# Embedding-row gather buffering: one landing slot per tile and unit, and the handshake between the Pool gathers and the TensorE transposes

A Trainium2 kernel in raw Bass, reviewed for correctness before it was run.

## The reference

~~~python
import numpy as np
import jax
import jax.numpy as jnp
def _softmax(x, axis=-1):
    return jax.nn.softmax(x, axis=axis)
def _gelu(x):
    return jax.nn.gelu(x, approximate=True)
def _silu(x):
    return jax.nn.silu(x)
def _sigmoid(x):
    return jax.nn.sigmoid(x)
def _layernorm(x, axis=-1, eps=1e-05):
    m = jnp.mean(x, axis=axis, keepdims=True)
    v = jnp.var(x, axis=axis, keepdims=True)
    return (x - m) / jnp.sqrt(v + eps)
def _scatter_add(tgt, idx, src, axis=0):
    return tgt.at[idx].add(src)
def _segment_sum(src, seg, n):
    return jax.ops.segment_sum(src, seg, n)
kernel_name = 'mk_dlrm_tower_d1_rec_r8_90fccf'
def setup_inputs(seed: int=0):
    np.random.seed(seed)
    _w = jnp.asarray
    def _rec_inputs():
        import jax
        import jax.numpy as jnp
        _tk = jax.random.key(seed)
        ids = jnp.stack([jax.random.randint(jax.random.fold_in(_tk, 200 + f), (512,), 0, v, jnp.int32) for f, v in enumerate([1250, 1000, 1250, 1250, 12500, 1250, 125000, 1000, 12500, 1250, 1250, 1250, 12500, 1000, 12500, 12500, 1000, 12500, 1250, 1000, 1250, 1000, 12500, 1000, 1250, 1000])], axis=1)
        tbl_0 = 0.05 * jax.random.normal(jax.random.fold_in(_tk, 500 + 0), (1250, 128), jnp.float32)
        tbl_1 = 0.05 * jax.random.normal(jax.random.fold_in(_tk, 500 + 1), (1000, 128), jnp.float32)
        tbl_2 = 0.05 * jax.random.normal(jax.random.fold_in(_tk, 500 + 2), (1250, 128), jnp.float32)
        tbl_3 = 0.05 * jax.random.normal(jax.random.fold_in(_tk, 500 + 3), (1250, 128), jnp.float32)
        tbl_4 = 0.05 * jax.random.normal(jax.random.fold_in(_tk, 500 + 4), (12500, 128), jnp.float32)
        tbl_5 = 0.05 * jax.random.normal(jax.random.fold_in(_tk, 500 + 5), (1250, 128), jnp.float32)
        tbl_6 = 0.05 * jax.random.normal(jax.random.fold_in(_tk, 500 + 6), (125000, 128), jnp.float32)
        tbl_7 = 0.05 * jax.random.normal(jax.random.fold_in(_tk, 500 + 7), (1000, 128), jnp.float32)
        tbl_8 = 0.05 * jax.random.normal(jax.random.fold_in(_tk, 500 + 8), (12500, 128), jnp.float32)
        tbl_9 = 0.05 * jax.random.normal(jax.random.fold_in(_tk, 500 + 9), (1250, 128), jnp.float32)
        tbl_10 = 0.05 * jax.random.normal(jax.random.fold_in(_tk, 500 + 10), (1250, 128), jnp.float32)
        tbl_11 = 0.05 * jax.random.normal(jax.random.fold_in(_tk, 500 + 11), (1250, 128), jnp.float32)
        tbl_12 = 0.05 * jax.random.normal(jax.random.fold_in(_tk, 500 + 12), (12500, 128), jnp.float32)
        tbl_13 = 0.05 * jax.random.normal(jax.random.fold_in(_tk, 500 + 13), (1000, 128), jnp.float32)
        tbl_14 = 0.05 * jax.random.normal(jax.random.fold_in(_tk, 500 + 14), (12500, 128), jnp.float32)
        tbl_15 = 0.05 * jax.random.normal(jax.random.fold_in(_tk, 500 + 15), (12500, 128), jnp.float32)
        tbl_16 = 0.05 * jax.random.normal(jax.random.fold_in(_tk, 500 + 16), (1000, 128), jnp.float32)
        tbl_17 = 0.05 * jax.random.normal(jax.random.fold_in(_tk, 500 + 17), (12500, 128), jnp.float32)
        tbl_18 = 0.05 * jax.random.normal(jax.random.fold_in(_tk, 500 + 18), (1250, 128), jnp.float32)
        tbl_19 = 0.05 * jax.random.normal(jax.random.fold_in(_tk, 500 + 19), (1000, 128), jnp.float32)
        tbl_20 = 0.05 * jax.random.normal(jax.random.fold_in(_tk, 500 + 20), (1250, 128), jnp.float32)
        tbl_21 = 0.05 * jax.random.normal(jax.random.fold_in(_tk, 500 + 21), (1000, 128), jnp.float32)
        tbl_22 = 0.05 * jax.random.normal(jax.random.fold_in(_tk, 500 + 22), (12500, 128), jnp.float32)
        tbl_23 = 0.05 * jax.random.normal(jax.random.fold_in(_tk, 500 + 23), (1000, 128), jnp.float32)
        tbl_24 = 0.05 * jax.random.normal(jax.random.fold_in(_tk, 500 + 24), (1250, 128), jnp.float32)
        tbl_25 = 0.05 * jax.random.normal(jax.random.fold_in(_tk, 500 + 25), (1000, 128), jnp.float32)
        _rk = jax.random.fold_in(_tk, 7)
        r_dense_features = -0.000520686 + 1.00062 * jax.random.normal(jax.random.fold_in(_rk, 101), (512, 128), jnp.float32)
        W_top1 = 0.0405887 * jax.random.normal(jax.random.fold_in(_tk, 801), (607, 512), jnp.float32)
        W_top2 = 0.0441942 * jax.random.normal(jax.random.fold_in(_tk, 802), (512, 256), jnp.float32)
        W_top3 = 0.0625 * jax.random.normal(jax.random.fold_in(_tk, 803), (256, 1), jnp.float32)
        b_top1 = jnp.zeros((512,), jnp.float32)
        b_top2 = jnp.zeros((256,), jnp.float32)
        return (r_dense_features, ids, tbl_0, tbl_1, tbl_2, tbl_3, tbl_4, tbl_5, tbl_6, tbl_7, tbl_8, tbl_9, tbl_10, tbl_11, tbl_12, tbl_13, tbl_14, tbl_15, tbl_16, tbl_17, tbl_18, tbl_19, tbl_20, tbl_21, tbl_22, tbl_23, tbl_24, tbl_25, W_top1, b_top1, W_top2, b_top2, W_top3)
    r_dense_features, ids, tbl_0, tbl_1, tbl_2, tbl_3, tbl_4, tbl_5, tbl_6, tbl_7, tbl_8, tbl_9, tbl_10, tbl_11, tbl_12, tbl_13, tbl_14, tbl_15, tbl_16, tbl_17, tbl_18, tbl_19, tbl_20, tbl_21, tbl_22, tbl_23, tbl_24, tbl_25, W_top1, b_top1, W_top2, b_top2, W_top3 = _rec_inputs()
    def _L0_rec_setup():
        import jax, jax.numpy as jnp
        import numpy as np
        NUM_SPARSE = 26
        EMBED_DIM = 128
        BATCH = 2048
        key = jax.random.key(seed)
        k1, k2 = jax.random.split(key)
        dense_features = jax.random.normal(k1, (BATCH, EMBED_DIM), dtype=jnp.float32)
        sparse_features = jax.random.normal(k2, (BATCH, NUM_SPARSE, EMBED_DIM), dtype=jnp.float32)
        return {'dense_features': dense_features, 'sparse_features': sparse_features}
    _L0_rec_all = _L0_rec_setup()
    _L0_rec_in = {k: v for k, v in _L0_rec_all.items() if k in ()}
    del _L0_rec_all
    return {'r_dense_features': r_dense_features, 'ids': ids, 'tbl_0': tbl_0, 'tbl_1': tbl_1, 'tbl_2': tbl_2, 'tbl_3': tbl_3, 'tbl_4': tbl_4, 'tbl_5': tbl_5, 'tbl_6': tbl_6, 'tbl_7': tbl_7, 'tbl_8': tbl_8, 'tbl_9': tbl_9, 'tbl_10': tbl_10, 'tbl_11': tbl_11, 'tbl_12': tbl_12, 'tbl_13': tbl_13, 'tbl_14': tbl_14, 'tbl_15': tbl_15, 'tbl_16': tbl_16, 'tbl_17': tbl_17, 'tbl_18': tbl_18, 'tbl_19': tbl_19, 'tbl_20': tbl_20, 'tbl_21': tbl_21, 'tbl_22': tbl_22, 'tbl_23': tbl_23, 'tbl_24': tbl_24, 'tbl_25': tbl_25, 'W_top1': W_top1, 'b_top1': b_top1, 'W_top2': W_top2, 'b_top2': b_top2, 'W_top3': W_top3}
def reference(r_dense_features, ids, tbl_0, tbl_1, tbl_2, tbl_3, tbl_4, tbl_5, tbl_6, tbl_7, tbl_8, tbl_9, tbl_10, tbl_11, tbl_12, tbl_13, tbl_14, tbl_15, tbl_16, tbl_17, tbl_18, tbl_19, tbl_20, tbl_21, tbl_22, tbl_23, tbl_24, tbl_25, W_top1, b_top1, W_top2, b_top2, W_top3):
    import jax
    import jax.numpy as jnp
    def _L0_rec_ref(dense_features, sparse_features):
        import jax, jax.numpy as jnp
        import numpy as np
        NUM_SPARSE = 26
        EMBED_DIM = 128
        BATCH = 2048
        F = NUM_SPARSE + 1
        combined = jnp.concatenate([dense_features[:, None, :], sparse_features], axis=1)
        interactions = jnp.einsum('bfd,bgd->bfg', combined, combined)
        iu, ju = jnp.triu_indices(F, k=1)
        interactions_flat = interactions[:, iu, ju]
        return jnp.concatenate([dense_features, interactions_flat], axis=1)
    e = jnp.stack([tbl_0[ids[:, 0]], tbl_1[ids[:, 1]], tbl_2[ids[:, 2]], tbl_3[ids[:, 3]], tbl_4[ids[:, 4]], tbl_5[ids[:, 5]], tbl_6[ids[:, 6]], tbl_7[ids[:, 7]], tbl_8[ids[:, 8]], tbl_9[ids[:, 9]], tbl_10[ids[:, 10]], tbl_11[ids[:, 11]], tbl_12[ids[:, 12]], tbl_13[ids[:, 13]], tbl_14[ids[:, 14]], tbl_15[ids[:, 15]], tbl_16[ids[:, 16]], tbl_17[ids[:, 17]], tbl_18[ids[:, 18]], tbl_19[ids[:, 19]], tbl_20[ids[:, 20]], tbl_21[ids[:, 21]], tbl_22[ids[:, 22]], tbl_23[ids[:, 23]], tbl_24[ids[:, 24]], tbl_25[ids[:, 25]]], axis=1)
    z = _L0_rec_ref(r_dense_features, e)
    z = z.reshape(z.shape[0], -1)
    h = jnp.concatenate([z, r_dense_features], axis=1)
    h = jnp.maximum(h @ W_top1 + b_top1, 0.0)
    h = jnp.maximum(h @ W_top2 + b_top2, 0.0)
    y = h @ W_top3
    return y
_drawn_inputs = setup_inputs
def setup_inputs(seed=0):
    import zlib
    import numpy as np
    out = dict(_drawn_inputs(seed))
    spreads = {'b_top1': (0.0, 0.1), 'b_top2': (0.0, 0.1)}
    factors = {}
    for name, (base, spread) in spreads.items():
        noise = np.random.default_rng([zlib.crc32(name.encode()), seed]).standard_normal(out[name].shape)
        drawn = base * np.exp(spread * noise) if base else spread * noise
        out[name] = jnp.asarray(drawn.astype(out[name].dtype))
    for name, factor in factors.items():
        out[name] = (out[name] * factor).astype(out[name].dtype)
    return out
~~~

## The kernel before

This version passed the check below.

~~~python
from contextlib import ExitStack
import numpy as np
import concourse.bass as bass
from concourse import mybir
F32 = mybir.dt.float32
F32R = mybir.dt.float32r
I32 = mybir.dt.int32
ALU = mybir.AluOpType
ACT = mybir.ActivationFunctionType
TABLES = 26
FEATURES = TABLES + 1
SLOTS = 32
COLUMNS = 14
PAIR_PARTS = 4
HOT = (1, 7, 13, 16, 19, 21)
GATHERED = tuple(i for i in range(TABLES) if i not in HOT)
GATHERS = len(GATHERED) // 2
GROUPS = tuple(range(min(4, GATHERS - n)) for n in range(0, GATHERS, 4))
EARLY = (2, 4)
FEATURE_OF = (0, *(1 + i for i in HOT), *(1 + i for i in GATHERED))
def pair_places():
    for k in range(4):
        for g in range(SLOTS):
            for i in range(PAIR_PARTS):
                c = 4 * i + k
                if g >= FEATURES or c >= COLUMNS:
                    yield 32 * k + g, i, None, False
                elif c + 1 <= g <= c + 13:
                    yield 32 * k + g, i, (c, g), False
                elif c + 14 < FEATURES and g != c + 14:
                    yield 32 * k + g, i, (min(g, c + 14), max(g, c + 14)), True
                else:
                    yield 32 * k + g, i, None, False
def dlrm_program(nc, ids, table_starts, gathered_tables, hot_ids, hot_tables, dense, w_dense, w_pairs, w2, columns,
                 late_rows, y):
    batch, dim = dense.shape
    P = 128
    tiles, units, unit = batch // P, 2, 64
    hidden1, hidden2 = w_pairs.shape[2], w2.shape[1]
    n1, n2 = hidden1 // P, hidden2 // P
    quads = 8
    halves = unit // 4 // quads
    n_hot = len(HOT)
    hot_rows = [next(r for r in range(P, 0, -1) if table.shape[0] % r == 0) for table in hot_tables]
    hot_parts = [table.shape[0] // r for table, r in zip(hot_tables, hot_rows)]
    max_parts = max(hot_parts)
    n_groups = len(GROUPS)
    ring = 6
    hot_list = [(n, c) for n in range(n_hot) for c in range(hot_parts[n])]
    act_share = [i for i, (n, c) in enumerate(hot_list) if c % 4 == 3]
    assert halves == 2 and n_groups == 3 and hidden1 == 512 and 1 + n_hot + 2 * GATHERS == FEATURES
    with ExitStack() as ctx:
        def sbuf(name, shape, dt=F32):
            return ctx.enter_context(nc.sbuf_tensor(name, shape, dt))
        def psum(name, shape):
            return ctx.enter_context(nc.psum_tensor(name, shape, F32))
        def sem(name):
            return ctx.enter_context(nc.semaphore(name))
        ids_sb = sbuf("ids_sb", [P, tiles * units, GATHERS], I32)
        starts_sb = sbuf("starts_sb", [P, GATHERS], I32)
        row_at = sbuf("row_at", [P, tiles * units, GATHERS], I32)
        rows = sbuf("rows", [P, units, GATHERS, dim])
        dense_rows = sbuf("dense_rows", [P, tiles, dim])
        whole_t = sbuf("whole_t", [P, 1 + n_hot, batch])
        features_t = sbuf("features_t", [P, P, SLOTS])
        pairs = sbuf("pairs", [P, PAIR_PARTS, P])
        late_sb = sbuf("late_sb", [P, PAIR_PARTS], I32)
        w_pairs_sb = sbuf("w_pairs_sb", [P, PAIR_PARTS, hidden1])
        w_dense_sb = sbuf("w_dense_sb", [P, 2, hidden1])
        w_dense_sum = sbuf("w_dense_sum", [P, hidden1])
        w2_sb = sbuf("w2_sb", [P, n1, hidden2])
        columns_sb = sbuf("columns_sb", [P, n1 + n2 + n2])
        b1_sb, b2_sb, w3_sb = columns_sb[:, 0:n1], columns_sb[:, n1:n1 + n2], columns_sb[:, n1 + n2:n1 + 2 * n2]
        hidden1_t = sbuf("hidden1_t", [P, n1, P])
        hidden2_t = sbuf("hidden2_t", [P, n2, P])
        y_row = sbuf("y_row", [1, batch])
        ident = sbuf("ident", [P, P])
        row_ids = sbuf("row_ids", [P, n_hot, max_parts])
        hot_ids_sb = sbuf("hot_ids_sb", [P, n_hot, batch], I32)
        table_sb = sbuf("table_sb", [P, n_hot, max_parts * dim])
        table_hi = sbuf("table_hi", [P, 2, max_parts * dim], F32R)
        table_lo = sbuf("table_lo", [P, 2, max_parts * dim], F32R)
        distance = sbuf("distance", [P, batch])
        one_hot = sbuf("one_hot", [P, ring, batch], F32R)
        turn_ps = psum("turn_ps", [P, 3, 512])
        gram_ps = psum("gram_ps", [P, 2, quads, P])
        dense_ps = psum("dense_ps", [P, 512])
        ids_in, dense_in, rows_found = sem("ids_in"), sem("dense_in"), sem("rows_found")
        hot_in = [sem(f"hot_in{n}") for n in range(n_hot)]
        weights_in = sem("weights_in")
        w_dense_summed, start_zeroed = sem("w_dense_summed"), sem("start_zeroed")
        ident_zeroed, ident_made, row_ids_made = sem("ident_zeroed"), sem("ident_made"), sem("row_ids_made")
        hi_made, lo_made, distance_made = sem("hi_made"), sem("lo_made"), sem("distance_made")
        one_hot_dve, one_hot_act = sem("one_hot_dve"), sem("one_hot_act")
        one_hot_used, whole_made, dense_turned = sem("one_hot_used"), sem("whole_made"), sem("dense_turned")
        rows_in = [[sem(f"rows_in{u}{n}") for n in range(n_groups)] for u in range(units)]
        turned = [[sem(f"turned{u}{n}") for n in range(n_groups)] for u in range(units)]
        placed_act, placed_dve, whole_placed = sem("placed_act"), sem("placed_dve"), sem("whole_placed")
        gram_done, pairs_plain, pairs_whole = sem("gram_done"), sem("pairs_plain"), sem("pairs_whole")
        layer1_done, layer1_out = sem("layer1_done"), sem("layer1_out")
        layer2_done, layer2_out = sem("layer2_done"), sem("layer2_out")
        layer3_done, y_out, y_stored = sem("layer3_done"), sem("y_out"), sem("y_stored")
        n_weight_loads = 5
        act_groups, dve_groups = range(0, n_groups, 2), range(1, n_groups, 2)
        slots = features_t[:, :, :].rearrange("p b s -> p s b")
        def wait_placed(engine, t, u, n):
            if n in act_groups:
                engine.wait_ge(placed_act, (t * units + u) * len(act_groups) + n // 2 + 1)
            else:
                engine.wait_ge(placed_dve, (t * units + u) * len(dve_groups) + n // 2 + 1)
        def place(copy, u, n):
            slot = 1 + n_hot + 8 * n
            count = 2 * len(GROUPS[n])
            src = turn_ps[:, n, 0:count * unit].rearrange("p (s b) -> p s b", b=unit)
            return copy(slots[:, slot:slot + count, u * unit:(u + 1) * unit], src)
        def pair_block(u, half, j, k, first, count):
            at = FEATURES * j + first + k
            src = gram_ps[32 * j:32 * j + 32, half, :, at:at + 4 * (count - 1) + 1:4].rearrange("p q i -> p i q")
            b = u * unit + half * quads * 4 + j
            return pairs[32 * k:32 * k + 32, 0:count, b:b + 4 * (quads - 1) + 1:4], src
        def hot_bank(n):
            return gram_ps[:, n % 2, 0:4, :].rearrange("p q c -> p (q c)")
        layer1_at = [dense_ps[:, m * P:(m + 1) * P] for m in range(n1)]
        layer2_at = [dense_ps[:, m * P:(m + 1) * P] for m in range(n2)]
        layer3_at = dense_ps[0:1, n2 * P:(n2 + 1) * P]
        last_layer1_at = [layer1_at[0], layer1_at[1], turn_ps[:, 0, 0:P], turn_ps[:, 0, P:2 * P]]
        last_layer2_at = [turn_ps[:, 1 + m, 0:P] for m in range(n2)]
        last_layer3_at = gram_ps[0:1, 0, 0, :]
        y_line = y.rearrange("(o b) c -> o (b c)", o=1)
        with nc.Block() as block:
            @block.sync
            def _(sp):
                sp.dma_start(ids_sb[:, :, :], ids).then_inc(ids_in, 16)
                sp.dma_start(starts_sb[:, :], table_starts).then_inc(ids_in, 16)
                for n, table in enumerate(hot_tables):
                    sp.dma_start(hot_ids_sb[:, n, :], hot_ids[n:n + 1, :].broadcast_to([P, batch])).then_inc(hot_in[n], 16)
                    if n > 0:
                        sp.dma_start(table_sb[0:hot_rows[n], n, 0:hot_parts[n] * dim],
                                     table.rearrange("(p c) d -> p (c d)", c=hot_parts[n])).then_inc(hot_in[n], 16)
                sp.dma_start(late_sb[:, :], late_rows).then_inc(weights_in, 16)
                sp.dma_start(w_dense_sb[:, :, :], w_dense.rearrange("c p n -> p c n")).then_inc(weights_in, 16)
                sp.dma_start(w_pairs_sb[:, :, :], w_pairs).then_inc(weights_in, 16)
                sp.dma_start(w2_sb[:, :, :], w2.rearrange("(c p) n -> p c n", p=P)).then_inc(weights_in, 16)
                with sp.Fori(0, tiles) as t:
                    sp.wait_ge(y_out, t + 1)
                    sp.dma_start(y_line[:, bass.ds(t * P, P)], y_row[0:1, bass.ds(t * P, P)]).then_inc(y_stored, 16)
                sp.wait_ge(y_stored, 16 * tiles)
            @block.gpsimd
            def _(pool):
                nc.gpsimd.memset(ident[:, :], 0.0).then_inc(ident_zeroed, 1)
                for n in range(n_hot):
                    nc.gpsimd.iota(row_ids[:, n, 0:hot_parts[n]], pattern=[[1, hot_parts[n]]], base=0,
                                   channel_multiplier=hot_parts[n], allow_small_or_imprecise_dtypes=True).then_inc(row_ids_made, 1)
                pool.wait_ge(ident_zeroed, 1)
                nc.gpsimd.affine_select(out=ident[:, :], in_=ident[:, :], compare_op=ALU.not_equal, fill=1.0,
                                        base=0, pattern=[[-1, P]], channel_multiplier=1).then_inc(ident_made, 1)
                pool.wait_ge(rows_found, 1)
                for t in range(tiles):
                    for u in range(units):
                        for n, group in enumerate(GROUPS):
                            if t >= 1:
                                pool.wait_ge(turned[u][n], t)
                            for m in group:
                                at = t * units + u
                                pool.indirect_dma_start(rows[:, u, 4 * n + m, :], None, gathered_tables,
                                                        bass.IndirectOffsetOnAxis(ap=row_at[:, at, 4 * n + m:4 * n + m + 1], axis=0)
                                                        ).then_inc(rows_in[u][n], 16)
            @block.scalar
            def _(act):
                act.dma_start(table_sb[0:hot_rows[0], 0, 0:hot_parts[0] * dim],
                              hot_tables[0].rearrange("(p c) d -> p (c d)", c=hot_parts[0])).then_inc(hot_in[0], 16)
                act.dma_start(dense_rows[:, :, :], dense.rearrange("(t p) d -> p t d", p=P)).then_inc(dense_in, 16)
                act.dma_start(columns_sb[:, :], columns).then_inc(weights_in, 16)
                def place_groups(t, u):
                    if t >= 1:
                        act.wait_ge(gram_done, ((t - 1) * units + u + 1) * halves)
                    for n in act_groups:
                        act.wait_ge(turned[u][n], t + 1)
                        place(act.copy, u, n).then_inc(placed_act, 1)
                def one_hot_part(i):
                    n, c = hot_list[i]
                    r = hot_rows[n]
                    if i >= ring:
                        act.wait_ge(one_hot_used, i - ring + 1)
                    if act_share.index(i) >= 1:
                        act.wait_ge(one_hot_act, act_share.index(i))
                    nc.scalar.activation(distance[0:r, :], hot_ids_sb[0:r, n, :], ACT.Abs, scale=-1.0,
                                         bias=row_ids[0:r, n, c:c + 1]).then_inc(distance_made, 1)
                    act.wait_ge(distance_made, act_share.index(i) + 1)
                    nc.scalar.activation(one_hot[0:r, i % ring, :], distance[0:r, :], ACT.Relu, scale=-1.0,
                                         bias=1.0).then_inc(one_hot_act, 1)
                act.wait_ge(row_ids_made, n_hot)
                for n in range(n_hot):
                    act.wait_ge(hot_in[n], 32)
                    if n >= 2:
                        act.wait_ge(one_hot_used, sum(hot_parts[:n - 1]))
                    r, c = hot_rows[n], hot_parts[n] * dim
                    nc.scalar.activation(table_hi[0:r, n % 2, 0:c], table_sb[0:r, n, 0:c], ACT.Copy).then_inc(hi_made, 1)
                    if n == 0:
                        act.wait_ge(dense_turned, 1)
                        nc.scalar.activation(whole_t[:, 0, :], turn_ps[:, 0, :], ACT.Copy).then_inc(whole_made, 1)
                    if n >= 2:
                        nc.scalar.activation(whole_t[:, n - 1, :], hot_bank(n - 2), ACT.Copy).then_inc(whole_made, 1)
                    if n - 1 in EARLY:
                        act.wait_ge(start_zeroed, 2)
                        place_groups(0, EARLY.index(n - 1))
                    for i in act_share:
                        if hot_list[i][0] == n:
                            one_hot_part(i)
                for n in range(n_hot - 2, n_hot):
                    act.wait_ge(one_hot_used, sum(hot_parts[:n + 1]))
                    nc.scalar.activation(whole_t[:, n + 1, :], hot_bank(n), ACT.Copy).then_inc(whole_made, 1)
                act.wait_ge(weights_in, 16 * n_weight_loads)
                def plain_pairs(t, u):
                    for half in range(halves):
                        act.wait_ge(gram_done, (t * units + u) * halves + half + 1)
                        for j in range(4):
                            for k in range(4):
                                last = act.copy(*pair_block(u, half, j, k, 0, len(range(k, COLUMNS, 4))))
                            last.then_inc(pairs_plain, 1)
                def layer1_relu(t, at, one_bank):
                    for m in range(n1):
                        if one_bank and m == 0:
                            act.wait_ge(layer1_done, 2 * t + 2)
                        if not one_bank and m % 2 == 0:
                            act.wait_ge(layer1_done, 2 * t + m // 2 + 1)
                        nc.scalar.activation(hidden1_t[:, m, :], at[m], ACT.Relu, bias=b1_sb[:, m:m + 1]).then_inc(layer1_out, 1)
                def layer2_relu(t, at):
                    act.wait_ge(layer2_done, t + 1)
                    for m in range(n2):
                        nc.scalar.activation(hidden2_t[:, m, :], at[m], ACT.Relu, bias=b2_sb[:, m:m + 1]).then_inc(layer2_out, 1)
                def results(t, at, own):
                    act.wait_ge(layer3_done, t + 1)
                    nc.scalar.activation(y_row[0:1, own], at, ACT.Copy).then_inc(y_out, 1)
                for t in range(tiles):
                    last = t == tiles - 1
                    plain_pairs(t, 0)
                    if t >= 1:
                        if last:
                            layer2_relu(t - 1, layer2_at)
                        place_groups(t, 1)
                        if not last:
                            layer2_relu(t - 1, layer2_at)
                    plain_pairs(t, 1)
                    if not last:
                        place_groups(t + 1, 0)
                    if t >= 1:
                        results(t - 1, layer3_at, slice((t - 1) * P, t * P))
                    layer1_relu(t, last_layer1_at if last else layer1_at, one_bank=not last)
                layer2_relu(tiles - 1, last_layer2_at)
                results(tiles - 1, last_layer3_at, slice(batch - P, batch))
            @block.vector
            def _(dve):
                nc.vector.memset(features_t[:, :, FEATURES:SLOTS], 0.0).then_inc(start_zeroed, 1)
                nc.vector.memset(pairs[:, PAIR_PARTS - 1, :], 0.0).then_inc(start_zeroed, 1)
                dve.wait_ge(ids_in, 32)
                starts = starts_sb[:, :].rearrange("p (o g) -> p o g", o=1).broadcast_to([P, tiles * units, GATHERS])
                nc.vector.tensor_tensor(row_at[:, :, :], ids_sb[:, :, :], starts, ALU.add).then_inc(rows_found, 1)
                dve.wait_ge(row_ids_made, n_hot)
                def place_whole(t, u):
                    b = t * P + u * unit
                    nc.vector.tensor_copy(slots[:, 0:1 + n_hot, u * unit:(u + 1) * unit],
                                          whole_t[:, :, b:b + unit]).then_inc(whole_placed, 1)
                def place_groups(t, u):
                    if t >= 1:
                        dve.wait_ge(gram_done, ((t - 1) * units + u + 1) * halves)
                        place_whole(t, u)
                    for n in dve_groups:
                        dve.wait_ge(turned[u][n], t + 1)
                        place(nc.vector.tensor_copy, u, n).then_inc(placed_dve, 1)
                def low_part(n):
                    r, c = hot_rows[n], hot_parts[n] * dim
                    dve.wait_ge(hi_made, n + 1)
                    nc.vector.tensor_tensor(table_lo[0:r, n % 2, 0:c], table_sb[0:r, n, 0:c],
                                            table_hi[0:r, n % 2, 0:c].bitcast(F32), ALU.subtract).then_inc(lo_made, 1)
                low_part(0)
                for i, (n, c) in enumerate(hot_list):
                    r = hot_rows[n]
                    if c == 0:
                        dve.wait_ge(hot_in[n], 32)
                    if i not in act_share:
                        if i >= ring:
                            dve.wait_ge(one_hot_used, i - ring + 1)
                        nc.vector.tensor_scalar(one_hot[0:r, i % ring, :], hot_ids_sb[0:r, n, :], row_ids[0:r, n, c:c + 1],
                                                None, ALU.is_equal).then_inc(one_hot_dve, 1)
                    if c == hot_parts[n] // 2 + 1 and n + 1 < n_hot:
                        low_part(n + 1)
                    if c == 2 and n - 1 in EARLY:
                        dve.wait_ge(start_zeroed, 2)
                        place_groups(0, EARLY.index(n - 1))
                dve.wait_ge(weights_in, 16 * n_weight_loads)
                nc.vector.tensor_tensor(w_dense_sum[:, :], w_dense_sb[:, 0, :], w_dense_sb[:, 1, :], ALU.add).then_inc(w_dense_summed, 1)
                dve.wait_ge(whole_made, 1 + n_hot)
                def late_pairs(t, u):
                    for half in range(halves):
                        for j in range(4):
                            dve.wait_ge(pairs_plain, ((t * units + u) * halves + half) * 4 + j + 1)
                            for k in range(4):
                                count = len(range(k, FEATURES - COLUMNS, 4))
                                dst, src = pair_block(u, half, j, k, COLUMNS, count)
                                late = late_sb[32 * k:32 * k + 32, 0:count].rearrange("p (i o) -> p i o", o=1)
                                last = nc.vector.copy_predicated(dst, late.broadcast_to([32, count, quads]), src)
                        last.then_inc(pairs_whole, 1)
                place_whole(0, 0)
                place_whole(0, 1)
                for t in range(tiles):
                    late_pairs(t, 0)
                    if t >= 1:
                        place_groups(t, 1)
                    late_pairs(t, 1)
                    if t + 1 < tiles:
                        place_groups(t + 1, 0)
            @block.tensor
            def _(pe):
                def transpose_groups(t, u):
                    for n, group in enumerate(GROUPS):
                        pe.wait_ge(rows_in[u][n], (t + 1) * 16 * len(group))
                        for m in group:
                            last = nc.tensor.transpose(turn_ps[:, n, m * P:(m + 1) * P], rows[:, u, 4 * n + m, :], ident[:, :])
                        last.then_inc(turned[u][n], 1)
                def products(t, u, first=False):
                    pe.wait_ge(whole_placed, t * units + u + 1)
                    for n in range(n_groups):
                        wait_placed(pe, t, u, n)
                    for half in range(halves):
                        if not first:
                            pe.wait_ge(pairs_whole, (t * units + u - 1) * halves + half + 1)
                        for q in range(quads):
                            b = u * unit + (half * quads + q) * 4
                            last = nc.tensor.matmul(gram_ps[:, half, q, 0:4 * FEATURES], features_t[:, b:b + 4, :],
                                                    features_t[:, b:b + 4, 0:FEATURES], start=True, stop=True)
                        last.then_inc(gram_done, 1)
                def layer1(t, at):
                    pe.wait_ge(pairs_whole, (t + 1) * units * halves)
                    for m in range(n1):
                        nc.tensor.matmul(at[m], w_dense_sum[:, m * P:(m + 1) * P], whole_t[:, 0, t * P:(t + 1) * P], start=True, stop=False)
                        for i in range(PAIR_PARTS):
                            last = nc.tensor.matmul(at[m], w_pairs_sb[:, i, m * P:(m + 1) * P], pairs[:, i, :],
                                                    start=False, stop=(i == PAIR_PARTS - 1))
                        if m % 2 == 1:
                            last.then_inc(layer1_done, 1)
                def layer2(t):
                    pe.wait_ge(layer1_out, (t + 1) * n1)
                    for m in range(n2):
                        for i in range(n1):
                            last = nc.tensor.matmul(layer2_at[m], w2_sb[:, i, m * P:(m + 1) * P],
                                                    hidden1_t[:, i, :], start=(i == 0), stop=(i == n1 - 1))
                    last.then_inc(layer2_done, 1)
                def layer3(t, at):
                    pe.wait_ge(layer2_out, (t + 1) * n2)
                    for i in range(n2):
                        last = nc.tensor.matmul(at, w3_sb[:, i:i + 1], hidden2_t[:, i, :], start=(i == 0), stop=(i == n2 - 1))
                    last.then_inc(layer3_done, 1)
                pe.wait_ge(ident_made, 1)
                pe.wait_ge(dense_in, 16)
                for t in range(tiles):
                    last = nc.tensor.transpose(turn_ps[:, 0, t * P:(t + 1) * P], dense_rows[:, t, :], ident[:, :])
                last.then_inc(dense_turned, 1)
                for i, (n, c) in enumerate(hot_list):
                    r = hot_rows[n]
                    if c == 0:
                        pe.wait_ge(lo_made, n + 1)
                        if n >= 2:
                            pe.wait_ge(whole_made, n)
                    if i in act_share:
                        pe.wait_ge(one_hot_act, act_share.index(i) + 1)
                    else:
                        pe.wait_ge(one_hot_dve, i + 1 - len([a for a in act_share if a < i]))
                    nc.tensor.matmul(hot_bank(n), table_hi[0:r, n % 2, c * dim:(c + 1) * dim],
                                     one_hot[0:r, i % ring, :], start=(c == 0), stop=False)
                    nc.tensor.matmul(hot_bank(n), table_lo[0:r, n % 2, c * dim:(c + 1) * dim],
                                     one_hot[0:r, i % ring, :], start=False, stop=(c == hot_parts[n] - 1)).then_inc(one_hot_used, 1)
                    if c == hot_parts[n] - 1 and n in EARLY:
                        u = EARLY.index(n)
                        pe.wait_ge(whole_made, 1)
                        if u == 1:
                            for g in range(n_groups):
                                wait_placed(pe, 0, 0, g)
                        transpose_groups(0, u)
                pe.wait_ge(whole_made, 1 + n_hot)
                pe.wait_ge(w_dense_summed, 1)
                for t in range(tiles):
                    last = t == tiles - 1
                    products(t, 0, first=(t == 0))
                    if t >= 1:
                        if last:
                            layer2(t - 1)
                        transpose_groups(t, 1)
                        if not last:
                            layer2(t - 1)
                    products(t, 1)
                    if not last:
                        transpose_groups(t + 1, 0)
                    if t >= 1:
                        layer3(t - 1, layer3_at)
                        pe.wait_ge(y_out, t)
                    layer1(t, last_layer1_at if last else layer1_at)
                for i in range(n1):
                    pe.wait_ge(layer1_out, (tiles - 1) * n1 + i + 1)
                    for m in range(n2):
                        last = nc.tensor.matmul(last_layer2_at[m], w2_sb[:, i, m * P:(m + 1) * P],
                                                hidden1_t[:, i, :], start=(i == 0), stop=(i == n1 - 1))
                last.then_inc(layer2_done, 1)
                layer3(tiles - 1, last_layer3_at)
def kernel(**inputs):
    import numpy as _np
    import concourse.bacc as _bacc
    from concourse import mybir as _mybir
    from concourse.bass_utils import run_bass_kernel_spmd as _run
    nc = _bacc.Bacc("TRN2", target_bir_lowering=False, num_devices=1)
    arrays = {}
    def give(name, a):
        a = _np.ascontiguousarray(a)
        arrays[f"in_{name}"] = a
        return nc.dram_tensor(f"in_{name}", a.shape, _mybir.dt.from_np(a.dtype), kind="ExternalInput").ap()
    w1 = _np.asarray(inputs["W_top1"])
    dim = inputs["r_dense_features"].shape[1]
    pair_row = {}
    for a in range(FEATURES):
        for b in range(a + 1, FEATURES):
            pair_row[a, b] = dim + len(pair_row)
    w_pairs = _np.zeros((128, PAIR_PARTS, w1.shape[1]), w1.dtype)
    late_rows = _np.zeros((128, PAIR_PARTS), _np.int32)
    for p, i, pair, late in pair_places():
        if pair is not None:
            w_pairs[p, i] = w1[pair_row[tuple(sorted(FEATURE_OF[s] for s in pair))]]
            late_rows[p, i] = late
    w_dense = _np.stack([w1[:dim], w1[dim + len(pair_row):]])
    columns = _np.concatenate([_np.asarray(inputs[n]).reshape(-1, 128).T for n in ("b_top1", "b_top2", "W_top3")], axis=1)
    tables = [_np.asarray(inputs[f"tbl_{i}"]) for i in range(TABLES)]
    ids = _np.asarray(inputs["ids"])
    gather_ids = ids[:, list(GATHERED)].reshape(-1, 64, GATHERS, 2).transpose(3, 1, 0, 2).reshape(128, -1, GATHERS)
    starts = _np.cumsum([0] + [tables[i].shape[0] for i in GATHERED])[:-1].astype(_np.int32)
    table_starts = _np.repeat(starts.reshape(GATHERS, 2).T, 64, axis=0)
    args = [
        give("ids", gather_ids),
        give("table_starts", table_starts),
        give("gathered_tables", _np.concatenate([tables[i] for i in GATHERED])),
        give("hot_ids", ids.T[list(HOT)]),
        [give(f"tbl_{i}", tables[i]) for i in HOT],
        give("dense", inputs["r_dense_features"]),
        give("w_dense", w_dense),
        give("w_pairs", w_pairs),
        give("w2", inputs["W_top2"]),
        give("columns", columns),
        give("late_rows", late_rows),
    ]
    y = nc.dram_tensor("y", (inputs["ids"].shape[0], 1), _mybir.dt.float32, kind="ExternalOutput").ap()
    dlrm_program(nc, *args, y)
    r = _run(nc, [arrays], core_ids=[0])
    return r.results[0]["y"]
~~~

## The change

The gathers used to land in two unit buffers that were reused on every tile, so Pool had to wait for TensorE to transpose a group before fetching that group for the next tile. SBUF has room to spare, so `rows` now holds a separate landing slot for each of the eight tile-and-unit steps. Pool can then issue all eighty row gathers back to back as soon as the row indices are ready. The transposes read the slot of their own step, and the later tiles should find their rows already on chip.

~~~diff
--- before.py
+++ after.py
@@ -58,9 +58,9 @@
             return ctx.enter_context(nc.semaphore(name))
         ids_sb = sbuf("ids_sb", [P, tiles * units, GATHERS], I32)
         starts_sb = sbuf("starts_sb", [P, GATHERS], I32)
         row_at = sbuf("row_at", [P, tiles * units, GATHERS], I32)
-        rows = sbuf("rows", [P, units, GATHERS, dim])
+        rows = sbuf("rows", [P, tiles * units, GATHERS, dim])
         dense_rows = sbuf("dense_rows", [P, tiles, dim])
         whole_t = sbuf("whole_t", [P, 1 + n_hot, batch])
         features_t = sbuf("features_t", [P, P, SLOTS])
         pairs = sbuf("pairs", [P, PAIR_PARTS, P])
@@ -157,13 +157,11 @@
                 pool.wait_ge(rows_found, 1)
                 for t in range(tiles):
                     for u in range(units):
                         for n, group in enumerate(GROUPS):
-                            if t >= 1:
-                                pool.wait_ge(turned[u][n], t)
                             for m in group:
                                 at = t * units + u
-                                pool.indirect_dma_start(rows[:, u, 4 * n + m, :], None, gathered_tables,
+                                pool.indirect_dma_start(rows[:, at, 4 * n + m, :], None, gathered_tables,
                                                         bass.IndirectOffsetOnAxis(ap=row_at[:, at, 4 * n + m:4 * n + m + 1], axis=0)
                                                         ).then_inc(rows_in[u][n], 16)
             @block.scalar
             def _(act):
@@ -315,9 +313,9 @@
                 def transpose_groups(t, u):
                     for n, group in enumerate(GROUPS):
                         pe.wait_ge(rows_in[u][n], (t + 1) * 16 * len(group))
                         for m in group:
-                            last = nc.tensor.transpose(turn_ps[:, n, m * P:(m + 1) * P], rows[:, u, 4 * n + m, :], ident[:, :])
+                            last = nc.tensor.transpose(turn_ps[:, n, m * P:(m + 1) * P], rows[:, t * units + u, 4 * n + m, :], ident[:, :])
                         last.then_inc(turned[u][n], 1)
                 def products(t, u, first=False):
                     pe.wait_ge(whole_placed, t * units + u + 1)
                     for n in range(n_groups):
~~~

## The check

The check is the build for the chip, then a run in the instruction-level simulator with its race detector on. The run must end, and the outputs must be finite and agree with the reference within bounds. The ways it can end:

A. it passes
B. a data race: two accesses to the same memory (SBUF, PSUM or DRAM) that nothing orders, a PSUM bank conflict among them
C. a semaphore race: a wait that different increments can meet, or an increment or clear that is not ordered with a wait and can change what the wait sees
D. deadlock or hang: instructions wait on each other for ever, whether the build finds the cycle, the simulator stops, or the run times out
E. NaN or inf turns up in an output or on the way
F. wrong values: finite, but they differ from the reference by more than the check allows
G. a read of memory that was never written or still holds another tile's data, or an access out of bounds
H. the build refuses the kernel: no space, an operand or instruction that the hardware rules do not allow, or a check of the builder such as low-precision accumulation
I. the chip stops the program with an error

## The review, before the run

**Sizes.** There are 4 tiles, 2 units, `GATHERS` = 10, and groups of 4, 4 and 2 gathers. `rows` grows from 2·10·128·4 = 10,240 to 40,960 bytes per partition. The other tensors come to about 127 KB, the largest being `table_sb` 24,576, `features_t` 16,384, `whole_t` 14,336, and `one_hot` and `hot_ids_sb` 12,288 each. The total is about 168 KB per partition, below the roughly 208 KiB usable. PSUM is untouched.

**Indices.** Writer and reader agree: Pool writes `rows[:, at, 4 * n + m, :]` with `at = t * units + u`, and TensorE reads `rows[:, t * units + u, 4 * n + m, :]`. The maxima are 7 and 9, both in bounds. Every slot read has a gather into it, and `row_at` is ordered by `pool.wait_ge(rows_found, 1)`.

**Reuse of `rows`.** Each slot is written once, so the write-after-read hazard is gone. For the bytes alone, the removed wait is unnecessary.

**`turned` and PSUM.** ScalarE and VectorE still wait for `turned[u][n]` at `t + 1`, and TensorE raises it once per trip. From tile 1 on, `turn_ps` banks are overwritten only after `products` has run `wait_placed` for the preceding step. Tile 0's second unit has its own `wait_placed`. None of this relied on Pool's removed wait.

**`rows_in`: the place that deserves the least trust.** The data slots went from 2 to 8, but the semaphores are still `rows_in[u][n]`, one per unit and group and shared by all four tiles. TensorE waits with `pe.wait_ge(rows_in[u][n], (t + 1) * 16 * len(group))`.

Take u = 0, n = 0. The thresholds are 64, 128, 192 and 256. Four gathers of tile 0 add 64, four of tile 1 add another 64, and so on.

In the old code, Pool passed `pool.wait_ge(turned[u][n], t)` before issuing tile t. TensorE reached that `turned` value only after its `rows_in` wait had seen the full count of tile t−1. At most one tile's gathers were therefore in flight on a semaphore, and a threshold could be met in only one way.

That wait is now deleted. After `rows_found` Pool blocks on nothing, so all 16 gathers that increment `rows_in[0][0]` can be in flight together. TensorE first waits for 64 only after hot table 2, so later tiles have plenty of time to contribute.

A DMA posts its 16 as separate +1s from 16 engines that finish independently. The Trainium skill's page "DMA: Bandwidth & Descriptors" says that two in-flight DMAs sharing a semaphore can satisfy a wait meant for the first, and asks for one semaphore per in-flight slot. Here 64 could be 48 from tile 0 and 16 from tile 1. The transpose would then read a slot of tile 0 whose rows have not all landed.

Issuing everything from one Pool queue does not close this, since nothing orders completion across engines. Four gathers of one group sharing a semaphore is fine, because the wait asks for their full sum. It fails only once the next tile's increments are possible before that wait. The thresholds 64, 128 and 192 are exposed; only 256, the final total, is unambiguous.

The rest of the kernel keeps to the safe pattern. `hot_in` has one semaphore per table, and `weights_in`, `ids_in` and `y_stored` are each waited on only at their full total.

**Deadlock.** Removing a wait cannot create a cycle, and all increments still arrive.

**Numerics.** Unchanged. If the simulator completes gathers in issue order, the values come out right, so a failure would be reported by the race detector on the semaphore. An unordered read of `rows` is the second-order symptom.

**Remedy.** Make `rows_in` per step, `rows_in[at][n]`, and wait for `16 * len(group)`. That is 24 semaphores instead of 6. The kernel has about 60 in all, so the 256 on the core, of which some are reserved, are not approached.

A 0.13, B 0.07, C 0.74, D 0.01, E 0.01, F 0.01, G 0.01, H 0.02, I 0.00

Forecast: C

## The result

The version failed with a semaphore race.

~~~text
SemaphoreRace: PE (I-1318) waits for semaphore $123 rows_in00 >= 64, which can be met by Pool (I-103) (incremented it to 16), Pool (I-106) (incremented it to 32), Pool (I-109) (incremented it to 48), Pool (I-112) (incremented it to 64) and also by Pool (I-163) (incremented it to 80), Pool (I-166) (incremented it to 96), Pool (I-169) (incremented it to 112), Pool (I-172) (incremented it to 128): on hardware the wait may pass after either.
~~~

## The repair

A later version passed the same check. Against the failing version:

~~~diff
--- before.py
+++ after.py
@@ -93,7 +93,7 @@
         hi_made, lo_made, distance_made = sem("hi_made"), sem("lo_made"), sem("distance_made")
         one_hot_dve, one_hot_act = sem("one_hot_dve"), sem("one_hot_act")
         one_hot_used, whole_made, dense_turned = sem("one_hot_used"), sem("whole_made"), sem("dense_turned")
-        rows_in = [[sem(f"rows_in{u}{n}") for n in range(n_groups)] for u in range(units)]
+        rows_in = [[sem(f"rows_in{at}_{n}") for n in range(n_groups)] for at in range(tiles * units)]
         turned = [[sem(f"turned{u}{n}") for n in range(n_groups)] for u in range(units)]
         placed_act, placed_dve, whole_placed = sem("placed_act"), sem("placed_dve"), sem("whole_placed")
         gram_done, pairs_plain, pairs_whole = sem("gram_done"), sem("pairs_plain"), sem("pairs_whole")
@@ -162,7 +162,7 @@
                                 at = t * units + u
                                 pool.indirect_dma_start(rows[:, at, 4 * n + m, :], None, gathered_tables,
                                                         bass.IndirectOffsetOnAxis(ap=row_at[:, at, 4 * n + m:4 * n + m + 1], axis=0)
-                                                        ).then_inc(rows_in[u][n], 16)
+                                                        ).then_inc(rows_in[at][n], 16)
             @block.scalar
             def _(act):
                 act.dma_start(table_sb[0:hot_rows[0], 0, 0:hot_parts[0] * dim],
@@ -312,7 +312,7 @@
             def _(pe):
                 def transpose_groups(t, u):
                     for n, group in enumerate(GROUPS):
-                        pe.wait_ge(rows_in[u][n], (t + 1) * 16 * len(group))
+                        pe.wait_ge(rows_in[t * units + u][n], 16 * len(group))
                         for m in group:
                             last = nc.tensor.transpose(turn_ps[:, n, m * P:(m + 1) * P], rows[:, t * units + u, 4 * n + m, :], ident[:, :])
                         last.then_inc(turned[u][n], 1)
~~~

## Which parts matter

Each of these was run through the same check:

- only the part of the repair at lines 96 to 96 (from `rows_in = [[sem(f"rows_in{u}{n}") for n in range(n_groups)] for u in r`) of the failing version: failed with a semaphore race ("SemaphoreRace: PE (I-1318) waits for semaphore $123 rows_in0_0 >= 64, which can be met by Pool (I-103) (incremented it to 16), Pool (I-106) (incremented it to 32), Pool (I-109) (incremented it to 48), Pool (I-112) (incremented it to 64) and also by Pool (I-163) (incremented it to 80), Pool (I-166) (incremented it to 96), Pool (I-169) (incremented it to 112), Pool (I-172) (incremented it to 128): on hardware the wait may pass after either.")
- only the part of the repair at lines 165 to 165 (from `).then_inc(rows_in[u][n], 16)`) of the failing version: was refused by the build ("IndexError: list index out of range /   line 447, in kernel: dlrm_program(nc, *args, y) /   line 148, in dlrm_program: @block.gpsimd")
- only the part of the repair at lines 315 to 315 (from `pe.wait_ge(rows_in[u][n], (t + 1) * 16 * len(group))`) of the failing version: was refused by the build ("IndexError: list index out of range /   line 447, in kernel: dlrm_program(nc, *args, y) /   line 311, in dlrm_program: @block.tensor")
- the repair without its part at lines 96 to 96 (from `rows_in = [[sem(f"rows_in{u}{n}") for n in range(n_groups)] for u in r`) of the failing version: was refused by the build ("IndexError: list index out of range /   line 447, in kernel: dlrm_program(nc, *args, y) /   line 148, in dlrm_program: @block.gpsimd")
- the repair without its part at lines 165 to 165 (from `).then_inc(rows_in[u][n], 16)`) of the failing version: failed with a semaphore race ("SemaphoreRace: PE (I-1318) waits for semaphore $123 rows_in0_0 >= 64, which can be met by Pool (I-103) (incremented it to 16), Pool (I-106) (incremented it to 32), Pool (I-109) (incremented it to 48), Pool (I-112) (incremented it to 64) and also by Pool (I-163) (incremented it to 80), Pool (I-166) (incremented it to 96), Pool (I-169) (incremented it to 112), Pool (I-172) (incremented it to 128): on hardware the wait may pass after either.")
- the repair without its part at lines 315 to 315 (from `pe.wait_ge(rows_in[u][n], (t + 1) * 16 * len(group))`) of the failing version: deadlocked ("DeadlockException: Deadlock detected! / simulate(): machine quiescent with 64 timeline(s) still parked — deadlock: /   core 0 I-1470: parked on DeviceAcquire { device: Engine { engine: PE, component: WAIT_STAGE }, role: OTHER, parts: DeviceParts { mask: 65535, mode: 0 } }")

## Why

The fault lies between two pairs of lines. On Pool, the change deleted `if t >= 1:` with `pool.wait_ge(turned[u][n], t)`. It left `.then_inc(rows_in[u][n], 16)` on the gathers and `pe.wait_ge(rows_in[u][n], (t + 1) * 16 * len(group))` on TensorE. The data buffer got one slot per step, but the semaphores stayed one per unit and group, shared by all four tiles.

Before the change, Pool issued tile t's gathers for a group only after `turned[u][n]` had reached t. TensorE raises `turned` to t only after its own `rows_in` wait for tile t−1 and the transposes that follow it. So no increment of tile t could exist while the wait for tile t−1 was still open, and each threshold had one way of being met. The deleted wait protected the reuse of `rows`, and it also kept the tiles' increments apart. Larger slots replace only the first service.

The message fits this count. Its eight Pool instructions form two sets of four, and within each set they are spaced by three. A step has ten gathers, so a step spans 30 instruction numbers and a tile of two steps spans 60. I-103, I-106, I-109 and I-112 are the four gathers of tile 0, unit 0, group 0. I-163 is 60 later, so I-163 to I-172 are the same group of tile 1. Both sets increment `rows_in00`, the first to 64 and the second to 128. TensorE's wait for 64 belongs to tile 0, and nothing holds back tile 1's increments until that wait has passed.

By the same arithmetic 128 and 192 are exposed too, and 256 is not because it is the final total. For the group of two the thresholds are 32, 64, 96 and 128, and again only the last is safe. The checker stopped at the first, so no run shows the others.

The repair makes a semaphore per step and group. `rows_in` gets eight rows, Pool increments `rows_in[at][n]`, and TensorE waits on `rows_in[t * units + u][n]` for `16 * len(group)`. Each semaphore's final total is now exactly what its one wait asks for, so only the complete landing of that group can meet it. This cures the fault, and Pool can still run ahead.

The runs of parts show that the three edits work only together:

- With line 96 alone, the old indices use only rows 0 and 1 of the longer list, and the same race returns under the name `rows_in0_0`.
- Line 165 alone, line 315 alone, or both without line 96 index past a list of two rows, and the build refuses them.
- Without line 165, tile 1's gathers still increment rows 0 and 1, and the same wait races.
- Without line 315, Pool raises `rows_in[0][0]` only to 64, while TensorE's `transpose_groups(1, 0)` waits for 128. In TensorE's order that call follows `products(0, 1)`. No later increment exists anywhere, so the wait can never be met, which fits the deadlock report. The report does not name the semaphore.

The enlarged `rows` and its two new indices are not at fault; the repaired version keeps them. Restoring Pool's `turned` wait with eight slots would bring back the old order but also keep Pool from issuing a group more than one tile ahead of its transposes; that is not run.

The evidence does not settle whether the simulator would have produced wrong values, or whether a data race on `rows` would have been reported next.

## On a chip

It can do harm on a chip: the Trainium skill's page "DMA: Bandwidth & Descriptors" says a DMA's 16 increments come from engines that finish independently, and reports stale partitions seen on trn2 when two DMAs in flight shared a semaphore. TensorE could then transpose a slot of `rows` that has not fully landed and carry wrong embeddings into the result. How often this kernel would hit it is not shown, since TensorE reaches its first `rows_in` wait only after three hot tables.

## The review in hindsight

The forecast was right, and the predicted wait and threshold are the ones in the message. The deciding step was to ask what the deleted wait had ordered besides the bytes. The review first granted that "For the bytes alone, the removed wait is unnecessary", then noted that "The data slots went from 2 to 8, but the semaphores are still `rows_in[u][n]`". It worked the thresholds 64, 128, 192 and 256 and saw that only the final total is unambiguous. Its remedy is the repair that passed.

One count was loose: "about 60 in all". The code creates 48 semaphores in the failing version and would create 66 with the remedy. The conclusion that the 256 on the core, of which some are reserved, are not approached still holds for these.

## What to carry to other kernels

When a change gives a buffer more slots and drops the wait that guarded reuse, check what else that wait ordered, above all the increments of a semaphore shared across trips. For each wait below a DMA semaphore's final total, ask whether a later transfer's increment can arrive before the increments that the wait counts have all landed; if it can, the threshold does not prove that the earlier transfers have landed. Give each in-flight slot its own semaphore, and change its creation, its increment and its waited value together, because here every tested subset raced, hung or failed to build.
